# A change to a kernel

A Trainium2 kernel in raw Bass. Each change is traced through the code before it is run; then its result is given, and at the end why.

## The inputs

From the reference program:

~~~python
kernel_name = 'mk_recurrent_d2_jaxref_r4_bf0de0'
~~~

The reference program's inputs, by name, type and shape:

~~~text
L0_attn_x: float32 [4, 2048, 256]
L0_attn_Wqkv: float32 [768, 256]
L0_attn_Wout: float32 [256, 256]
L0_ffn_weight_fp8: float32 [256, 256]
L0_ffn_bias: float32 [256]
L0_ffn_input_scale: float32 [1]
L0_ffn_weight_scale: float32 [1]
L1_attn_wq: float32 [256, 256]
L1_attn_bq: float32 [256]
L1_attn_wk: float32 [256, 256]
L1_attn_bk: float32 [256]
L1_attn_wv: float32 [256, 256]
L1_attn_bv: float32 [256]
L1_attn_wo: float32 [256, 256]
L1_attn_bo: float32 [256]
L1_ffn_wg: float32 [256, 8]
L1_ffn_w1: float32 [8, 256, 1024]
L1_ffn_b1: float32 [8, 1024]
L1_ffn_w2: float32 [8, 1024, 256]
L1_ffn_b2: float32 [8, 256]
~~~

## The kernel

This version passes the check below. Parts that the changes do not touch are left out, as marked.

~~~python
from contextlib import ExitStack
import numpy as np
import concourse.bass as bass
from concourse import mybir
ALU = mybir.AluOpType
ACT = mybir.ActivationFunctionType
AX = mybir.AxisListType.X
F32 = mybir.dt.float32
BF16 = mybir.dt.bfloat16
F8 = mybir.dt.float8e4
I32 = mybir.dt.int32
U32 = mybir.dt.uint32
P = 128
B, M, D = 4, 2048, 256
T = B * M
H, HD = 16, 16
SEG, DIL, BLK = 512, 8, 64
NSEG = T // SEG
SPB = M // SEG
KN = SEG // DIL
NBLK = SEG // BLK
DC = D // P
TT = SEG // P
NT = T // P
E, TOPK, HID = 8, 2, 1024
CAP = TOPK * ((T + E - 1) // E)
NSLOT = E * CAP
SCALE = HD ** -0.5
LN_EPS = 1e-5
DEN_EPS = 1e-10
FP8_MAX = 448.0
G = 4
NG = H // G
NGROUPS = B * NG
NQT = M // P
HW = 32
PIECE = 3
STACK = 6 * HD
ROWS = STACK + PIECE
Q_PIECES = (0, 0, 1, 0, 1, 2)
K_PIECES = (0, 1, 0, 2, 1, 0)
RSQRT_MAGIC = 0x5F3759DF
LOWEST = -3.0e38
MASKED = -1.0e30
class Events:
    def __init__(self, nc, ctx, prefix, counts, dma, bare=()):
        self.bare = bare
        self.k, self.unit, self.sem = {}, {}, {}
        for name, k in counts.items():
            self.k[name], self.unit[name] = k, 16 if name in dma else 1
            self.sem[name] = ctx.enter_context(nc.semaphore(f"{prefix}_{name}"))
    def start(self, e):
        for name, s in self.sem.items():
            if name not in self.bare:
                e.sem_inc(s, self.unit[name])
    def at(self, name, n, j):
        return (n * self.k[name] + j + (name not in self.bare)) * self.unit[name]
    def wait(self, e, name, n, j):
        e.wait_ge(self.sem[name], self.at(name, n, j))
    def done(self, ins, name):
        return ins.then_inc(self.sem[name], self.unit[name])
class Steps:
    def __init__(self, e, sem, base, ev=None):
        self.e, self.sem, self.base, self.n, self.ev = e, sem, base, 0, ev
        self.last = None
    def step(self, n):
        self.at, self.seen = n, {}
    def then(self, ins):
        self.n += 1
        self.last = self.sem, self.base + self.n
        return ins.then_inc(self.sem, 1)
    def mark(self, ins, name):
        self.seen[name] = self.seen.get(name, 0) + 1
        self.last = self.ev.sem[name], self.ev.at(name, self.at, self.seen[name])
        return self.ev.done(ins, name)
    def settle(self, passed=None):
        self.e.wait_ge(*self.last)
        if passed is not None:
            self.e.sem_inc(passed, 1)
def layers_phase(nc, io, dram):
    with ExitStack() as ctx:
        def sb(name, shape, dt=F32):
            return ctx.enter_context(nc.sbuf_tensor("a_" + name, shape, dt))
        def ps(name, shape, dt=F32):
            return ctx.enter_context(nc.psum_tensor("a_" + name, shape, dt))
# ... lines 86 to 118 left out
        kbd = sb("kbd", [P, DC, H // DC, KN])
        vbd = sb("vbd", [P, H // 2, 2 * HW])
        keymax = sb("keymax", [P, 2, NBLK])
        shifted = sb("shifted", [P, 2, SEG])
# ... lines 123 to 136 left out
        piece = [sb(f"piece{i}", [P, 2, 2, SEG], BF16) for i in range(PIECE)]
        v32 = sb("v32", [P, TT, H, HW])
        logit = sb("logit", [P, TT, E])
        tb = ps("tb", [P, DC, SEG])
        pb = ps("pb", [P, 2, SEG])
        kv = ps("kv", [P, SEG])
        sc = ps("sc", [P, 2, SEG])
        ob = ps("ob", [P, SEG])
        NP0 = H // 2
        counts = dict(
            var=1, rstd=1, xn=1, tr=1, trc=2, q=1, qc=1, kv=1, kvc=1, ff=2, ffc=2, quant=1,
            s=NP0, shift=NP0, wexp=NP0, pv=NP0, oc=4, ot=4, norm=4, ytr=1, ytc=2,
            so=2, sog=2, ez=2, gate=1, x1=1, x1_out=1,
            var1=1, rstd1=1, xn1=1, xn1_out=1, tr1=1, tr1c=2, pj=2, pjc=4, rot=1, p1=1, p2=1, p3=1,
            qk_out=12, vj=4, vjc=4, v_out=NG, l_out=1)
        counts.update(x_in0=1, x_in1=1)
        ev = Events(nc, ctx, "a", counts, {"x_in0", "x_in1", "x1_out", "xn1_out", "qk_out", "v_out", "l_out"})
        consts = ctx.enter_context(nc.semaphore("a_consts"))
        ready = ctx.enter_context(nc.semaphore("a_ready"))
        passed = ctx.enter_context(nc.semaphore("a_passed"))
        dve_step = ctx.enter_context(nc.semaphore("a_dve_step"))
        setup_step = ctx.enter_context(nc.semaphore("a_setup_step"))
        NCONST = 13
        pool_step = ctx.enter_context(nc.semaphore("a_pool_step"))
        DVE_STEPS = 228
        POOL_STEPS = SPB * 2 * (3 * 4 - 1)
        with nc.Block() as block:
            @block.sync
            def _(sp):
# ... lines 166 to 178 left out
                ]
                assert len(loads) == NCONST
                for out, in_ in loads:
                    sp.dma_start(out, in_).then_inc(consts, 16)
                with sp.Fori(0, B) as b:
                    for c in range(SPB):
                        n = b * SPB + c
                        for ahead in range(c if c == 0 else c + 1, min(c + 2, SPB)):
                            ev.wait(sp, "x1", n, 0)
                            src = io["x"][bass.ds(b, 1), ahead * SEG:(ahead + 1) * SEG, :]
# ... lines 189 to 210 left out
            def _(pool):
                with pool.Fori(0, B) as b:
                    ps_ = Steps(pool, pool_step, b * POOL_STEPS, ev)
                    ps_.last = ev.sem["rstd1"], ev.at("rstd1", b * SPB, 0)
                    for c in range(SPB):
                        n = b * SPB + c
                        ps_.step(n)
                        for var, rs, i in (("var", "rstd", 0), ("var1", "rstd1", 1)):
# ... lines 219 to 221 left out
                            for step in range(3):
                                start = seed[:, i].bitcast(F32) if step == 0 else root
                                ps_.then(pool.tensor_tensor(tmp, start, start, ALU.mult))
                                ps_.settle()
# ... lines 226 to 236 left out
            def _(pe):
                pe.wait_ge(consts, 16 * NCONST)
                pe.wait_ge(ready, 1)
                with pe.Fori(0, B) as b:
                    for c in range(SPB):
# ... lines 242 to 256 left out
                        for m in range(DC):
                            for k in range(DC):
                                pe.matmul(kv[:, m * KN:(m + 1) * KN], wqkv0[:, k, D + m * P:D + (m + 1) * P],
                                          xnT[:, k, ::DIL], start=(k == 0), stop=(k == DC - 1))
                        for half in range(2):
                            for k in range(DC):
                                last = pe.matmul(kv[half * KN:(half + 1) * KN, D:2 * D], xnT[:, k, ::DIL],
                                                 wqkv0[:, k, 2 * D:3 * D], start=(k == 0), stop=(k == DC - 1))
                        ev.done(last, "kv")
                        ev.wait(pe, "kvc", n, 1)
                        ev.wait(pe, "qc", n, 1)
                        def values(p):
                            ev.wait(pe, "wexp", n, p + 1)
                            if p % 2 == 0:
                                ev.wait(pe, "oc", n, p // 2)
                            r = (p % 2) * 2 * HW
                            ev.done(pe.matmul(ob[r:r + 2 * HW, :], vbd[:, p, :], wexp[:, p % 2, :],
                                              start=True, stop=True), "pv")
                        def turn(g):
                            ev.wait(pe, "oc", n, g + 1)
                            ev.wait(pe, "norm", n, g)
                            for t in range(TT):
                                last = pe.transpose(kv[:, t * P:(t + 1) * P], oT[:, g % 2, t * P:(t + 1) * P], ident[:])
                            ev.done(last, "ot")
                        for p in range(NP0 + 1):
                            if p < NP0:
                                m, a = p // (NP0 // DC), 2 * (p % (NP0 // DC))
                                ev.wait(pe, "shift", n, max(p - 1, 0))
                                ev.done(pe.matmul(sc[:, p % 2, :], kbd[:, m, a:a + 2, :].rearrange("p a k -> p (a k)"),
                                                  qT[:, m, :], start=True, stop=True), "s")
                            if 1 <= p <= NP0:
                                values(p - 1)
                            if p >= 3 and p % 2 == 1:
                                turn((p - 3) // 2)
                        turn(3)
                        ev.wait(pe, "quant", n, 1)
                        for f in range(2):
# ... lines 294 to 322 left out
                        for m in range(2):
                            if m == 0:
                                ev.wait(pe, "ffc", n, 2)
                            else:
                                ev.wait(pe, "pjc", n, 2)
                            for f in range(2):
# ... lines 329 to 344 left out
            def _(act):
                act.wait_ge(consts, 16 * NCONST)
                act.wait_ge(ready, 1)
                with act.Fori(0, B) as b:
                    for c in range(SPB):
# ... lines 350 to 356 left out
                        ev.done(act.activation(qT[:].rearrange("p k t -> p (k t)"), pb[:].rearrange("p k t -> p (k t)"),
                                               ACT.Copy), "qc")
                        def out_copy(g):
                            ev.wait(act, "pv", n, 2 * g + 2)
                            ev.wait(act, "ot", n, max(g - 1, 0))
                            ev.done(act.activation(oT[:, g % 2, :], ob[:], ACT.Copy), "oc")
                        for p in range(NP0):
                            ev.wait(act, "shift", n, p + 1)
                            ev.wait(act, "pv", n, max(p - 1, 0))
                            ev.done(act.activation(wexp[:, p % 2, :], shifted[:, p % 2, :], ACT.Exp, scale=SCALE), "wexp")
                            if p % 2 == 1:
                                out_copy(p // 2)
                        ev.wait(act, "ytr", n, 1)
                        ev.wait(act, "so", n, 0)
# ... lines 371 to 392 left out
            def _(dve):
# ... lines 394 to 409 left out
                setup.then(dve.memset(vbd[0:KN, :, HD:HD + 1], 1.0))
                setup.then(dve.memset(vbd[KN:P, :, HW + HD:HW + HD + 1], 1.0))
                setup.settle()
                dve.sem_inc(ready, 1)
                with dve.Fori(0, B) as b:
                    st = Steps(dve, dve_step, b * DVE_STEPS, ev)
                    st.last = ev.sem["vjc"], ev.at("vjc", b * SPB, 0)
                    def norm_tokens(src, dst, i, n, var, rs, done):
                        for t in range(TT):
# ... lines 419 to 435 left out
                    for c in range(SPB):
# ... lines 437 to 443 left out
                        ev.wait(dve, "kv", n, 1)
                        ev.wait(dve, "pv", n, 0)
                        for m in range(DC):
                            st.then(dve.tensor_tensor(
# ... lines 448 to 450 left out
                        st.then(dve.tensor_copy(vbd[0:KN, :, 0:HD], heads[0:KN, :, 0, :]))
                        st.mark((dve.tensor_copy(vbd[KN:P, :, HW:HW + HD], heads[KN:P, :, 1, :])), "kvc")
                        def normalise(g):
                            ev.wait(dve, "ot", n, g + 1)
                            turned = kv[:].rearrange("p (t h w) -> p t h w", t=TT, w=HW)
                            st.then(dve.tensor_scalar(den[:], turned[:, :, :, HD], DEN_EPS, None, ALU.add))
                            st.settle()
                            st.then(dve.reciprocal(rden[:], den[:]))
                            st.settle()
                            if g == 0:
                                ev.wait(dve, "ytr", n, 0)
                            out = y[:, :, g * G * HD:(g + 1) * G * HD].rearrange("p t (h d) -> p t h d", d=HD)
                            st.mark((dve.tensor_tensor(
                                out, turned[:, :, :, 0:HD], rden[:].unsqueeze(3).to_broadcast([P, TT, G, HD]),
                                ALU.mult)), "norm")
                        for p in range(NP0):
# ... lines 467 to 474 left out
                            if p == 0:
# ... lines 476 to 491 left out
                                st.mark((dve.copy_predicated(xq[:], is_big[:], doubled[:])), "quant")
                            if p >= 3 and p % 2 == 1:
                                normalise((p - 3) // 2)
                        normalise(3)
                        for f in range(2):
                            ev.wait(dve, "ff", n, f + 1)
# ... lines 498 to 549 left out
def route_phase(nc, io, dram, keep):
    with ExitStack() as ctx:
        def sb(name, shape, dt=F32):
            return ctx.enter_context(nc.sbuf_tensor("r_" + name, shape, dt))
        def sem(name):
            return ctx.enter_context(nc.semaphore("r_" + name))
        KT = TOPK * NT
        before = sb("before", [P, P], BF16)
# ... lines 558 to 578 left out
        inside = ctx.enter_context(nc.psum_tensor("r_inside", [P, KT * E], F32))
        totals = ctx.enter_context(nc.psum_tensor("r_totals", [P, KT * E], F32))
# ... lines 581 to 583 left out
        with nc.Block() as block:
            @block.sync
            def _(sp):
                for out, in_ in ((before[:], io["c_before"]), (ones[:], io["c_ones"][:, 0:P]),
                                 (expert[:], io["c_expert"]), (spill[:], io["c_spill"]),
                                 (keep["token"][:], io["c_token"]),
                                 (logit[:], dram["logits"].rearrange("(t p) e -> p t e", p=P))):
                    sp.dma_start(out, in_).then_inc(loads, 16)
                sp.wait_ge(zeroed, 1)
                sp.dma_start(dram["table"][0:NSLOT, :].rearrange("(p f) o -> p (f o)", p=P), zero[:]).then_inc(table_zero, 16)
                sp.wait_ge(table_zero, 16)
            @block.tensor
            def _(pe):
                pe.wait_ge(hots, 1)
                for out, w in ((inside, before), (totals, ones)):
                    for f in range(2):
                        cols = slice(f * 512, (f + 1) * 512)
                        last = pe.matmul(out[:, cols], w[:], hotb[:, cols], start=True, stop=True)
                last.then_inc(prefix, 1)
            @block.scalar
            def _(act):
                act.wait_ge(shifted, 1)
                act.activation(score[:], logit[:], ACT.Exp).then_inc(weights, 1)
            @block.vector
            def _(dve):
                steps = [0]
                def then(ins):
                    steps[0] += 1
                    ins.then_inc(step, 1)
                    dve.wait_ge(step, steps[0])
                wide = lambda a: a.unsqueeze(2).to_broadcast([P, NT, E])
                ids = expert[:].unsqueeze(1).to_broadcast([P, NT, E])
# ... lines 616 to 624 left out
                for k in range(TOPK):
                    s = score if k == 0 else rest
                    then(dve.tensor_reduce(best[:, k], s[:], AX, ALU.max))
                    then(dve.tensor_tensor(below[:], s[:], wide(best[:, k]), ALU.is_lt))
# ... lines 629 to 662 left out
def attend_phase(nc, io, dram, keep):
    with ExitStack() as ctx:
        def sb(name, shape, dt=F32):
            return ctx.enter_context(nc.sbuf_tensor("at_" + name, shape, dt))
        def ps(name, shape, dt=F32):
            return ctx.enter_context(nc.psum_tensor("at_" + name, shape, dt))
        NBUF, NE = 3, 2 * G
# ... lines 670 to 674 left out
        ks = sb("ks", [ROWS, NBUF, G, M], BF16)
        vs = sb("vs", [P, NBUF, NQT, G * HW])
        ex = sb("ex", [P, NE, 2 * SEG])
        part = sb("part", [P, G * NQT, SPB])
        negmax = sb("negmax", [P, G * NQT])
# ... lines 680 to 687 left out
        st = ps("st", [P, 2, 2 * SEG])
        ob = ps("ob", [P, SEG])
        misc = ps("misc", [P, SEG])
        steps = []
        for qc in range(SPB):
            first = TT * qc
            for j in range(0, first, 2):
                steps.append((qc, [(j, 0, SEG), (j + 1, SEG, SEG)]))
            steps.append((qc, [(first, 0, SEG), (first + 1, SEG, SEG - P), (first + 3, 2 * SEG - P, P)]))
            steps.append((qc, [(first + 2, 0, SEG - 2 * P)]))
        NS = len(steps)
        NU = NS * G
        last_of = [max(s for s in range(NS) if steps[s][0] == qc) for qc in range(SPB)]
        chunks = [(h, qt, ch) for h in range(G) for qt in range(NQT) for ch in range(qt // TT + 1)]
        NC = len(chunks)
        PER = NC // NU
        assert PER * NU == NC
        counts = dict(s1=NC, mx=NC, neg=1, negT=1, mT=1, m_in=PIECE, st=NU, ex=NU, pv=NS, oc=SPB, ot=SPB,
                      norm=SPB, y_out0=SPB // 2, y_out1=SPB // 2, rden=SPB)
        for i in range(NBUF):
            counts[f"in{i}"] = 1
        NLOAD = 2 * 12 + 2
        ev = Events(nc, ctx, "at", counts, {"m_in", "y_out0", "y_out1"})
        for i in range(NBUF):
            ev.unit[f"in{i}"] = 16 * NLOAD
        consts = ctx.enter_context(nc.semaphore("at_consts"))
        ready = ctx.enter_context(nc.semaphore("at_ready"))
        passed = ctx.enter_context(nc.semaphore("at_passed"))
        setup = ctx.enter_context(nc.semaphore("at_setup"))
        mstep = ctx.enter_context(nc.semaphore("at_mstep"))
        scat_copy = ctx.enter_context(nc.semaphore("at_scat_copy"))
        scattered = ctx.enter_context(nc.semaphore("at_scattered"))
        def group_loop(e, body):
            with e.Fori(0, (NGROUPS - 1) // NBUF) as i:
                for r in range(NBUF):
                    body(i * NBUF + r, r, i, True)
            body(NGROUPS - 1, (NGROUPS - 1) % NBUF, (NGROUPS - 1) // NBUF, False)
        def turn_of(g_const, i, r):
            return i + r // NBUF
        with nc.Block() as block:
            @block.sync
            def _(sp):
# ... lines 730 to 736 left out
                def load(g, r):
                    for m, rows, pieces in ((0, qs, Q_PIECES), (1, ks, K_PIECES)):
                        for s, i in enumerate(pieces):
                            for f in range(2):
                                at = s * HD + f * (HD // 2)
                                src = dram["qk"][m, g, i, f, :, :].rearrange("o (h j) t -> j (o h) t", j=HD // 2)
                                sp.dma_start(rows[at:at + HD // 2, r], src).then_inc(ev.sem[f"in{r}"], 16)
                    for f in range(2):
                        src = dram["v"][g, f * (M // 2):(f + 1) * (M // 2), :].rearrange("o (t p) w -> p (o t) w", p=P)
                        sp.dma_start(vs[:, r, f * (NQT // 2):(f + 1) * (NQT // 2)], src).then_inc(ev.sem[f"in{r}"], 16)
                def maxima(g, r):
                    ev.wait(sp, "mT", g, 1)
                    for i in range(PIECE):
                        dst = qs[STACK + i:STACK + i + 1, r].rearrange("o h (t p) -> o (h t) p", p=P)
                        ev.done(sp.dma_start(dst, mT[:, i, :]), "m_in")
                def group(g, r, more):
                    for qc in range(SPB):
                        ev.wait(sp, "norm", g, qc + 1)
                        dst = dram["y"][bass.ds(g, 1), qc * SEG:(qc + 1) * SEG, :]
                        ev.done(sp.dma_start(dst.rearrange("o (t p) d -> p (o t) d", p=P), yout[:, qc % 2]), f"y_out{qc % 2}")
                load(slice(0, 1), 0)
                load(slice(1, 2), 1)
                maxima(0, 0)
                def turn(i, loads):
                    for r in range(NBUF):
                        g = i * NBUF + r
                        if r < loads:
                            ev.wait(sp, "pv", g, 0)
                            sp.sem_inc(passed, 1)
                            load(bass.ds(g + 2, 1), (r + 2) % NBUF)
                        group(g, r, True)
                        maxima(g + 1, (r + 1) % NBUF)
                NTURN = (NGROUPS - 1) // NBUF
                with sp.Fori(0, NTURN - 1) as i:
                    turn(i, NBUF)
                turn(NTURN - 1, NBUF - 1)
                group(NGROUPS - 1, 0, False)
                for k in range(2):
                    sp.wait_ge(ev.sem[f"y_out{k}"], 16 * (NGROUPS * SPB // 2 + 1))
            @block.gpsimd
            def _(pool):
                pool.wait_ge(ready, 1)
                def scatter(i):
                    pool.tensor_copy(idx[:], keep["dest"][:, :, bass.ds(i, 1)].rearrange("p k o -> p (k o)")).then_inc(scat_copy, 1)
                    pool.tensor_copy(tok[:, 0:1], keep["token"][:, bass.ds(i, 1)]).then_inc(scat_copy, 1)
                    pool.wait_ge(scat_copy, 2 * i + 2)
                    pool.sem_inc(passed, 1)
                    for k in range(TOPK):
                        pool.indirect_dma_start(
                            out=dram["table"], out_offset=bass.IndirectOffsetOnAxis(ap=idx[:, k:k + 1], axis=0),
                            in_=tok[:, 0:1], in_offset=None).then_inc(scattered, 16)
                scatter(0)
                with pool.Fori(1, NT) as i:
                    pool.wait_ge(scattered, 16 * TOPK * i)
                    pool.sem_inc(passed, 1)
                    scatter(i)
                pool.wait_ge(scattered, 16 * TOPK * NT)
            @block.tensor
            def _(pe):
                pe.wait_ge(consts, 16 * (4 + 2 * NBUF))
                pe.wait_ge(ready, 1)
                def row_scores(g, r, n):
                    h, qt, ch = chunks[n]
                    w = min(SEG, (qt + 1) * P - ch * SEG)
                    diag = ch == qt // TT
                    ev.wait(pe, "mx", g, max(n - 1, 0))
                    out = p1[:, n % 2, 0:w]
                    last = pe.matmul(out, qs[0:STACK, r, h, qt * P:(qt + 1) * P], ks[0:STACK, r, h, ch * SEG:ch * SEG + w],
                                     start=True, stop=not diag)
                    if diag:
                        last = pe.matmul(out[:, w - P:w], identb[:], mask_q[:], start=False, stop=True)
                    ev.done(last, "s1")
                def turn_maxima(g):
                    ev.wait(pe, "neg", g, 1)
                    pe.sem_inc(passed, 1)
                    ev.done(pe.transpose(misc[0:G * NQT, 0:P], negmax[:], ident[:]), "negT")
                def key_scores(g, r, u):
                    s, h = u // G, u % G
                    qc, tiles = steps[s]
                    ev.wait(pe, "ex", g, max(u - 1, 0))
                    for kt, at, w in tiles:
                        diag = kt >= TT * qc
                        out = st[:, u % 2, at:at + w]
                        q0 = (qc + 1) * SEG - w
                        last = pe.matmul(out, ks[:, r, h, kt * P:(kt + 1) * P], qs[:, r, h, q0:q0 + w],
                                         start=True, stop=not diag)
                        if diag:
                            last = pe.matmul(out[:, 0:P], identb[:], mask_k[:], start=False, stop=True)
                    ev.done(last, "st")
                def values(g, r, s):
                    qc, tiles = steps[s]
                    ev.wait(pe, "ex", g, G * s + G)
                    if s == 0 or steps[s - 1][0] != qc:
                        ev.wait(pe, "oc", g, qc)
                    for kt, at, w in tiles:
                        for h in range(G):
                            last = pe.matmul(ob[h * HW:(h + 1) * HW, SEG - w:SEG], vs[:, r, kt, h * HW:(h + 1) * HW],
                                             ex[:, (G * s + h) % NE, at:at + w], start=(kt == 0),
                                             stop=(s == last_of[qc] and kt == tiles[-1][0]),
                                             skip_group_check=True)
                    ev.done(last, "pv")
                def turn(g, qc):
                    ev.wait(pe, "oc", g, qc + 1)
                    ev.wait(pe, "norm", g, qc)
                    for t in range(TT):
                        last = pe.transpose(misc[:, t * P:(t + 1) * P], osb[:, t * P:(t + 1) * P], ident[:])
                    ev.done(last, "ot")
                def group(g, r, i, more):
                    ev.wait(pe, "m_in", g, PIECE)
                    if more:
                        ev.wait(pe, f"in{(r + 1) % NBUF}", i + (r + 1) // NBUF, 1)
                    for u in range(NU):
                        s, h = u // G, u % G
                        key_scores(g, r, u)
                        if more:
                            for n in range(PER * u, PER * (u + 1)):
                                row_scores(g + 1, (r + 1) % NBUF, n)
                        if h == 1 and s >= 1:
                            values(g, r, s - 1)
                        if h == 3 and s >= 1 and s - 1 in last_of:
                            turn(g, last_of.index(s - 1))
                    values(g, r, NS - 1)
                    turn(g, SPB - 1)
                    if more:
                        ev.wait(pe, "norm", g, SPB)
                        turn_maxima(g + 1)
                ev.wait(pe, "in0", 0, 1)
                for n in range(NC):
                    row_scores(0, 0, n)
                turn_maxima(0)
                group_loop(pe, group)
            @block.scalar
            def _(act):
                act.wait_ge(ready, 1)
                def out_copy(g, qc):
                    ev.wait(act, "pv", g, last_of[qc] + 1)
                    ev.wait(act, "ot", g, qc)
                    ev.done(act.activation(osb[:], ob[:], ACT.Copy), "oc")
                def group(g, r, i, more):
                    for u in range(NU):
                        s, h = u // G, u % G
                        width = steps[s][1][-1][1] + steps[s][1][-1][2]
                        ev.wait(act, "st", g, u + 1)
                        if s >= 2:
                            ev.wait(act, "pv", g, s - 1)
                        elif h == 0 and s == 0:
                            ev.wait(act, "pv", g, 0)
                        ev.done(act.activation(ex[:, u % NE, 0:width], st[:, u % 2, 0:width], ACT.Exp, scale=SCALE), "ex")
                        if h == 1 and s >= 1 and s - 1 in last_of:
                            out_copy(g, last_of.index(s - 1))
                    out_copy(g, SPB - 1)
                group_loop(act, group)
            @block.vector
            def _(dve):
                ev.start(dve)
                dve.memset(part[:], LOWEST).then_inc(setup, 1)
                dve.wait_ge(setup, 1)
                dve.sem_inc(ready, 1)
                def chunk_max(g, n):
                    h, qt, ch = chunks[n]
                    w = min(SEG, (qt + 1) * P - ch * SEG)
                    ev.wait(dve, "s1", g, n + 1)
                    at = h * NQT + qt
                    ev.done(dve.tensor_reduce(part[:, at, ch:ch + 1], p1[:, n % 2, 0:w], AX, ALU.max), "mx")
                def negate(g):
                    ev.wait(dve, "mx", g, NC)
                    dve.tensor_reduce(negmax[:], part[:], AX, ALU.max).then_inc(mstep, 1)
                    dve.wait_ge(mstep, 4 * g + 1)
                    ev.done(dve.tensor_scalar(negmax[:], negmax[:], -1.0, None, ALU.mult), "neg")
                def split(g):
                    ev.wait(dve, "negT", g, 1)
                    ev.wait(dve, "m_in", g, 0)
                    src = misc[0:G * NQT, 0:P]
                    dve.tensor_copy(mT[:, 0], src).then_inc(mstep, 1)
                    dve.wait_ge(mstep, 4 * g + 2)
                    dve.tensor_tensor(restT[:], src, mT[:, 0], ALU.subtract).then_inc(mstep, 1)
                    dve.wait_ge(mstep, 4 * g + 3)
                    dve.tensor_copy(mT[:, 1], restT[:]).then_inc(mstep, 1)
                    dve.wait_ge(mstep, 4 * g + 4)
                    ev.done(dve.tensor_tensor(mT[:, 2], restT[:], mT[:, 1], ALU.subtract), "mT")
                def normalise(g, qc):
                    ev.wait(dve, "ot", g, qc + 1)
                    turned = misc[:].rearrange("p (t h w) -> p t h w", t=TT, w=HW)
                    ev.wait(dve, f"y_out{qc % 2}", g, qc // 2)
                    ev.done(dve.reciprocal(rden[:], turned[:, :, :, HD]), "rden")
                    ev.wait(dve, "rden", g, qc + 1)
                    out = yout[:, qc % 2].rearrange("p t (h d) -> p t h d", d=HD)
                    ev.done(dve.tensor_tensor(out, turned[:, :, :, 0:HD], rden[:].unsqueeze(3).to_broadcast([P, TT, G, HD]),
                                              ALU.mult), "norm")
                def group(g, r, i, more):
                    for u in range(NU):
                        s, h = u // G, u % G
                        if more:
                            for n in range(PER * u, PER * (u + 1)):
                                chunk_max(g + 1, n)
                        if h == 3 and s >= 1 and s - 1 in last_of:
                            normalise(g, last_of.index(s - 1))
                    if more:
                        negate(g + 1)
                    normalise(g, SPB - 1)
                    if more:
                        split(g + 1)
                for n in range(NC):
                    chunk_max(0, n)
                negate(0)
                split(0)
                group_loop(dve, group)
def experts_phase(nc, io, dram):
    with ExitStack() as ctx:
        def sb(name, shape, dt=F32):
            return ctx.enter_context(nc.sbuf_tensor("e_" + name, shape, dt))
        def ps(name, shape, dt=F32):
            return ctx.enter_context(nc.psum_tensor("e_" + name, shape, dt))
        HC = HID // P
        NCH = CAP // SEG
        ident = sb("ident", [P, P])
        b1 = sb("b1", [P, E, HC])
        b2 = sb("b2", [P, E, D])
        w1 = sb("w1", [P, 2, DC, HID])
        w2 = sb("w2", [P, 2, HC, D])
        table = sb("table", [P, 2, CAP // P], I32)
        xg = sb("xg", [P, 2, TT, D])
        xT = sb("xT", [P, 2, DC, SEG])
        hT = sb("hT", [P, 2, HC, SEG])
        og = sb("og", [P, 2, TT, D])
        b2now = sb("b2now", [P, 2, D])
        b1now = sb("b1now", [P, 2, HC])
        tb = ps("tb", [P, DC, SEG])
        hb = ps("hb", [P, 2, SEG])
        ob = ps("ob", [P, 2, SEG])
        TURN = 2 * NCH
        counts = dict(tr=1, trc=DC, h=HC, relu=HC // 2, relu2=HC // 2, o=TT, oc=TT, out0=1, out1=1)
        ev = Events(nc, ctx, "e", counts, {"out0", "out1"})
        wev = Events(nc, ctx, "ew", dict(w0=2, w1=2, t0=1, t1=1, now=4, g0=TT, g1=TT), {"w0", "w1", "t0", "t1", "g0", "g1"}, {"g0", "g1"})
        consts = ctx.enter_context(nc.semaphore("e_consts"))
        ready = ctx.enter_context(nc.semaphore("e_ready"))
        passed = ctx.enter_context(nc.semaphore("e_passed"))
        with nc.Block() as block:
            @block.sync
            def _(sp):
                for out, in_ in ((ident[:], io["c_ident"]), (b1[:], io["b1T"]), (b2[:], io["b2"].partition_broadcast(P))):
                    sp.dma_start(out, in_).then_inc(consts, 16)
                sp.wait_ge(ready, 1)
                def load(i, u, chunks_before):
                    ev.wait(sp, "o", chunks_before, 0)
                    sp.sem_inc(passed, 1)
                    e = bass.ds(2 * i + u, 1)
                    wev.done(sp.dma_start(table[:, u], dram["table"][bass.ds((2 * i + u) * CAP, CAP), :].rearrange("(p c) o -> p (c o)", p=P)), f"t{u}")
                    wev.done(sp.dma_start(w1[:, u], io["w1"][e].rearrange("o (k p) h -> p (o k) h", p=P)), f"w{u}")
                    wev.done(sp.dma_start(w2[:, u], io["w2"][e].rearrange("o (k p) d -> p (o k) d", p=P)), f"w{u}")
                with sp.Fori(0, E // 2) as i:
                    for u in range(2):
                        load(i, u, i * TURN + u * NCH - NCH if u else i * TURN)
                    for u in range(2):
                        for q in range(NCH):
                            n = i * TURN + u * NCH + q
                            ev.wait(sp, "oc", n, TT)
                            sp.sem_inc(passed, 1)
                            rows = dram["eo"][bass.ds((2 * i + u) * CAP, CAP), :].rearrange("(p c) d -> p c d", p=P)
                            ev.done(sp.dma_start(rows[:, q * TT:(q + 1) * TT, :], og[:, q % 2]), f"out{q % 2}")
                for k in range(2):
                    sp.wait_ge(ev.sem[f"out{k}"], 16 * (E * NCH // 2 + 1))
            @block.gpsimd
            def _(pool):
                pool.wait_ge(ready, 1)
                with pool.Fori(0, E // 2) as i:
                    for u in range(2):
                        wev.wait(pool, f"t{u}", i, 1)
                        for q in range(NCH):
                            n = i * TURN + u * NCH + q
                            ev.wait(pool, "tr", n - 1 if u or q else n, 0)
                            pool.sem_inc(passed, 1)
                            for t in range(TT):
                                c = q * TT + t
                                pool.indirect_dma_start(
                                    out=xg[:, q % 2, t, :], out_offset=None, in_=dram["xn1"],
                                    in_offset=bass.IndirectOffsetOnAxis(ap=table[:, u, c:c + 1], axis=0)
                                ).then_inc(wev.sem[f"g{q % 2}"], 16)
            @block.tensor
            def _(pe):
                pe.wait_ge(consts, 48)
                pe.wait_ge(ready, 1)
                def turn(i, c):
                    n = i * TURN + c
                    wev.wait(pe, f"g{c % 2}", i * (TURN // 2) + c // 2, TT)
                    ev.wait(pe, "trc", n, 0)
                    for k in range(DC):
                        for t in range(TT):
                            last = pe.transpose(tb[:, k, t * P:(t + 1) * P], xg[:, c % 2, t, k * P:(k + 1) * P], ident[:])
                    ev.done(last, "tr")
                with pe.Fori(0, E // 2) as i:
                    turn(i, 0)
                    for c in range(TURN):
                        n = i * TURN + c
# ... lines 1031 to 1040 left out
                        if c < TURN - 1:
                            turn(i, c + 1)
                        ev.wait(pe, "relu", n, HC // 2)
                        ev.wait(pe, "relu2", n, HC // 2)
                        for t in range(TT):
                            ev.wait(pe, "oc", n, max(t - 1, 0))
                            for m in range(HC):
                                last = pe.matmul(ob[:, t % 2, 0:D], hT[:, c % 2, m, t * P:(t + 1) * P], w2[:, u, m, :],
                                                 start=(m == 0), stop=(m == HC - 1))
                            ev.done(last, "o")
# ... lines 1051 to 1070 left out
            def _(dve):
# ... lines 1072 to 1075 left out
                with dve.Fori(0, E // 2) as i:
                    for c in range(TURN):
# ... lines 1078 to 1091 left out
                        for t in range(TT):
                            ev.wait(dve, "o", n, t + 1)
                            if t == 0:
                                ev.wait(dve, f"out{c % 2}", i * (TURN // 2) + c // 2, 0)
                            ev.done(dve.tensor_tensor(og[:, c % 2, t, :], ob[:, t % 2, 0:D], b2now[:, u], ALU.add), "oc")
def combine_phase(nc, io, dram, keep, out):
    with ExitStack() as ctx:
        def sb(name, shape, dt=F32):
            return ctx.enter_context(nc.sbuf_tensor("f_" + name, shape, dt))
        def ps(name, shape, dt=F32):
            return ctx.enter_context(nc.psum_tensor("f_" + name, shape, dt))
# ... lines 1103 to 1119 left out
        ev = Events(nc, ctx, "f", dict(slot=2, tr=1, trc=DC, so=2, sb=2, z=1, th=1, res=1), set())
        par = Events(nc, ctx, "fp", inputs, set(inputs), {"rows0", "rows1"})
        consts = ctx.enter_context(nc.semaphore("f_consts"))
        ready = ctx.enter_context(nc.semaphore("f_ready"))
        passed = ctx.enter_context(nc.semaphore("f_passed"))
        dve_step = ctx.enter_context(nc.semaphore("f_dve_step"))
        DVE_STEPS = SPB * 9
        out_rows = out.rearrange("b m d -> (b m) d")
        with nc.Block() as block:
            @block.sync
            def _(sp):
# ... lines 1131 to 1134 left out
                with sp.Fori(0, B) as b:
                    for c in range(SPB):
                        n = b * SPB + c
                        for ahead in range(c if c == 0 else c + 1, min(c + 2, SPB)):
                            ev.wait(sp, "res", n, 0)
                            k = ahead % 2
# ... lines 1141 to 1150 left out
            def _(pool):
                pool.wait_ge(ready, 1)
                with pool.Fori(0, B) as b:
                    for c in range(SPB):
                        n = b * SPB + c
                        ev.wait(pool, "slot", n, 2)
                        ev.wait(pool, "z", n - 1 if c else n, 0)
                        pool.sem_inc(passed, 1)
                        for k in range(TOPK):
# ... lines 1160 to 1187 left out
            def _(act):
                act.wait_ge(ready, 1)
                with act.Fori(0, B) as b:
                    for c in range(SPB):
                        n = b * SPB + c
                        ev.wait(act, "tr", n, 1)
                        ev.wait(act, "so", n, 0)
                        for k in range(DC):
                            ev.done(act.activation(yT[:, k, :], tb[:, k, :], ACT.Copy), "trc")
                        ev.wait(act, "z", n, 1)
                        ev.wait(act, "res", n, 0)
                        ev.done(act.activation(th[:], z[:], ACT.Tanh, scale=0.5), "th")
            @block.vector
            def _(dve):
# ... lines 1202 to 1205 left out
                with dve.Fori(0, B) as b:
                    st = Steps(dve, dve_step, b * DVE_STEPS, ev)
                    st.last = ev.sem["res"], ev.at("res", b * SPB, 0)
                    def places(c):
                        cols = bass.ds(b * (M // P) + c * TT, TT)
                        n = b * SPB + c
                        ev.wait(dve, "z", n - 1 if c else n, 0)
                        dve.sem_inc(passed, 1)
                        ev.done(dve.tensor_copy(slot[:, c % 2], keep["slot"][:, :, cols]), "slot")
                        ev.done(dve.tensor_copy(gate[:, c % 2], keep["gate"][:, :, cols]), "slot")
                    places(0)
                    for c in range(SPB):
# ... lines 1218 to 1228 left out
                        for t in range(TT):
                            last = dve.scalar_tensor_tensor(out=z[:, t], in0=rows[:, k, 0, t], scalar=gate[:, k, 0, t:t + 1],
                                                            in1=s[:, t], op0=ALU.mult, op1=ALU.add)
                            st.mark(last, "z") if t == TT - 1 else st.then(last)
                        st.settle()
                        for f in range(2):
# ... lines 1235 to 1247 left out
def build(nc, io, out):
    with ExitStack() as ctx:
        dram = {name: nc.dram_tensor("s_" + name, shape, dt, kind="Internal").ap() for name, shape, dt in SCRATCH}
        keep = {name: ctx.enter_context(nc.sbuf_tensor("keep_" + name, shape, dt)) for name, shape, dt in (
            ("slot", [P, TOPK, NT], I32), ("dest", [P, TOPK, NT], I32), ("gate", [P, TOPK, NT], F32),
            ("token", [P, NT], I32))}
        layers_phase(nc, io, dram)
        route_phase(nc, io, dram, keep)
        attend_phase(nc, io, dram, keep)
        experts_phase(nc, io, dram)
        combine_phase(nc, io, dram, keep, out)
SCRATCH = [
    ("x1", (T, D), F32), ("xn1", (T, D), F32), ("qk", (2, NGROUPS, PIECE, 2, G * HD // 2, M), BF16),
    ("v", (NGROUPS, M, G * HW), F32), ("logits", (T, E), F32), ("table", (NSLOT + TOPK * T, 1), I32),
    ("y", (NGROUPS, M, G * HD), F32), ("eo", (NSLOT, D), F32),
]
def constants():
# ... lines 1265 to 1269 left out
    return {
# ... lines 1271 to 1278 left out
        "c_expert": np.tile(np.arange(E, dtype=np.float32), (P, 1)),
# ... lines 1280 to 1282 left out
def layout(a):
    t = lambda w: np.ascontiguousarray(np.asarray(w).T)
    pairs = lambda w: np.asarray(w).reshape(H, HD // 2, 2, -1).transpose(2, 0, 1, 3).reshape(D, -1)
    bias = lambda v: pairs(np.asarray(v)[:, None]).reshape(2, P)
    return {
        "x": np.asarray(a["L0_attn_x"]),
        "wqkv0T": t(a["L0_attn_Wqkv"]), "wout0T": t(a["L0_attn_Wout"]), "wfT": t(a["L0_ffn_weight_fp8"]),
# ... lines 1290 to 1299 left out
def kernel(**inputs):
    import concourse.bacc as _bacc
    from concourse.bass_utils import run_bass_kernel_spmd as _run
    arrays = {**layout(inputs), **constants()}
    nc = _bacc.Bacc("TRN2", target_bir_lowering=False, num_devices=1)
    io = {name: nc.dram_tensor(name, a.shape, mybir.dt.from_np(a.dtype), kind="ExternalInput").ap()
          for name, a in arrays.items()}
    out = nc.dram_tensor("out", (B, M, D), F32, kind="ExternalOutput").ap()
    build(nc, io, out)
    r = _run(nc, [arrays], core_ids=[0])
    return r.results[0]["out"]
~~~

## The check

Each version is built for the chip and then run in the instruction-level simulator with its race detector on. The run must end, and the outputs must be finite and agree with the reference within bounds. A version can fail by a data race, a semaphore race, a deadlock, NaN or inf, wrong values, a read of memory that it has not written, or a refusal by the build. The simulator fills memory that was never written with NaN and refuses most reads of bytes that still belong to an earlier tile.

## Change 1, to the kernel above

~~~diff
--- before.py
+++ after.py
@@ -823,18 +823,21 @@
                         if diag:
                             last = pe.matmul(out[:, 0:P], identb[:], mask_k[:], start=False, stop=True)
                     ev.done(last, "st")
-                def values(g, r, s):
+                def values(g, r, s, half):
                     qc, tiles = steps[s]
-                    ev.wait(pe, "ex", g, G * s + G)
-                    if s == 0 or steps[s - 1][0] != qc:
-                        ev.wait(pe, "oc", g, qc)
-                    for kt, at, w in tiles:
+                    if half == 0:
+                        ev.wait(pe, "ex", g, G * s + G)
+                        if s == 0 or steps[s - 1][0] != qc:
+                            ev.wait(pe, "oc", g, qc)
+                    cut = (len(tiles) + 1) // 2
+                    for kt, at, w in tiles[:cut] if half == 0 else tiles[cut:]:
                         for h in range(G):
                             last = pe.matmul(ob[h * HW:(h + 1) * HW, SEG - w:SEG], vs[:, r, kt, h * HW:(h + 1) * HW],
                                              ex[:, (G * s + h) % NE, at:at + w], start=(kt == 0),
                                              stop=(s == last_of[qc] and kt == tiles[-1][0]),
                                              skip_group_check=True)
-                    ev.done(last, "pv")
+                    if half == (len(tiles) > 1):
+                        ev.done(last, "pv")
                 def turn(g, qc):
                     ev.wait(pe, "oc", g, qc + 1)
                     ev.wait(pe, "norm", g, qc)
@@ -847,15 +850,17 @@
                         ev.wait(pe, f"in{(r + 1) % NBUF}", i + (r + 1) // NBUF, 1)
                     for u in range(NU):
                         s, h = u // G, u % G
-                        key_scores(g, r, u)
-                        if more:
-                            for n in range(PER * u, PER * (u + 1)):
+                        for n in range(PER * u, PER * (u + 1)):
+                            if n == PER * u + 1:
+                                key_scores(g, r, u)
+                            if more:
                                 row_scores(g + 1, (r + 1) % NBUF, n)
-                        if h == 1 and s >= 1:
-                            values(g, r, s - 1)
-                        if h == 3 and s >= 1 and s - 1 in last_of:
-                            turn(g, last_of.index(s - 1))
-                    values(g, r, NS - 1)
+                        if h % 2 == 1 and s >= 1:
+                            values(g, r, s - 1, h // 2)
+                        if h == 2 and s >= 2 and s - 2 in last_of:
+                            turn(g, last_of.index(s - 2))
+                    for half in range(2):
+                        values(g, r, NS - 1, half)
                     turn(g, SPB - 1)
                     if more:
                         ev.wait(pe, "norm", g, SPB)
@@ -882,8 +887,8 @@
                         elif h == 0 and s == 0:
                             ev.wait(act, "pv", g, 0)
                         ev.done(act.activation(ex[:, u % NE, 0:width], st[:, u % 2, 0:width], ACT.Exp, scale=SCALE), "ex")
-                        if h == 1 and s >= 1 and s - 1 in last_of:
-                            out_copy(g, last_of.index(s - 1))
+                        if h == 0 and s >= 2 and s - 2 in last_of:
+                            out_copy(g, last_of.index(s - 2))
                     out_copy(g, SPB - 1)
                 group_loop(act, group)
             @block.vector
@@ -929,8 +934,8 @@
                         if more:
                             for n in range(PER * u, PER * (u + 1)):
                                 chunk_max(g + 1, n)
-                        if h == 3 and s >= 1 and s - 1 in last_of:
-                            normalise(g, last_of.index(s - 1))
+                        if h == 3 and s >= 2 and s - 2 in last_of:
+                            normalise(g, last_of.index(s - 2))
                     if more:
                         negate(g + 1)
                     normalise(g, SPB - 1)
~~~

### Trace

1. Hunks in order.
 - `values` gains `half`. The `ex` and `oc` waits go under `half == 0`, `tiles` is cut in two, and `pv` is marked only when `half == (len(tiles) > 1)`. It touches PSUM `ob`, SBUF `ex` and `vs`, and semaphores `ex`, `oc`, `pv`.
 - In PE `group`, `key_scores` moves between the unit's two `row_scores` calls, `values` runs at h=1 and h=3, and `turn` moves to h=2 with `s - 2`. It touches `st`, `p1`, `ob`, `misc`.
 - In ACT `group`, `out_copy` moves from h=1 with `s - 1` to h=0 with `s - 2`. It touches `ob`, `osb`, `oc`.
 - In DVE `group`, `normalise` stays at h=3 but uses `s - 2`. It touches `misc`, `rden`, `yout`.

2. Numbers. The schedule loop gives qc=0: s0 (tiles 0, 1, 3), s1 (tile 2). qc=1 is s2..s5, qc=2 is s6..s11, qc=3 is s12..s19. So NS=20, NU=80, `last_of = [1, 5, 11, 19]`. Chunks are 4·(4+8+12+16)=160, so PER=2. Of the step lengths, s1, s5, s11, s19 have one tile; s0, s4, s10, s18 have three; the rest have two.

3. Is every tile multiplied once and `pv` marked once per step?
 - Length 1: cut=1, so half 0 takes the tile; `0 == False` holds and marks. Half 1 has an empty slice, `1 == False` fails, and the unbound `last` is never touched.
 - Length 2: cut=1, one tile each; half 1 marks since `1 == True`.
 - Length 3: cut=2, two tiles then one; half 1 marks.
 - `h // 2` gives 0 at h=1 and 1 at h=3, for s-1 from 0 to 18; the closing loop does s19 in both halves.
 
 That makes 20 marks, equal to `pv=NS`, in step order.

4. Does `key_scores` still run for every unit, including the final group? The loop is `for n in range(PER * u, PER * (u + 1))`, two values, and `n == PER * u + 1` is met at the second. The test is outside `if more`, so the last group also gets it once per unit. PE order becomes row 2u, key u, row 2u+1.

5. Do the row/key waits make a cycle?
 - Row n waits `mx` for n-1 maxima, so chunks up to n-2. At u=14, row 28 needs chunk 26, which DVE does at its unit 13; row 29 needs chunk 27.
 - Key u waits `ex` for u-1, so exps up to u-2. ACT exp u needs key u, issued earlier.
 - At u=0, row 0 of g+1 waits for all maxima of group g, done before `negate(g)`. Key 0 waits for the previous group's exps, done before its last values.
 
 Each wait names work issued earlier on PE. `p1[:, n % 2]` and `st[:, u % 2]` keep their reuse guards, because those waits lie inside the moved functions.

6. Are the first reads of a group covered? The group opens with waits on `m_in` and `in{r+1}` before any unit. Row scores of g+1 read only `qs[0:STACK]`, the newly loaded slot; key scores of g read slot r, including the rows covered by `m_in`. The loads of slot r were waited for in the preceding group, or by `ev.wait(pe, "in0", 0, 1)`. PE executes those waits earlier in its stream, so the move does not lose them.

7. Are `ex` slots overwritten too early, now that `pv` arrives at h=3? Step s reuses the slots of s-2, and ACT waits `ev.wait(act, "pv", g, s - 1)`, which covers steps 0 to s-2. For s=2 it needs pv of s0, marked on PE at u=7; exp 8 needs key 8, issued at u=8. No cycle: PE at u=7 needs `ex` only up to 4, taken at u=5 for s0. Half 1 of s0 reads `ex` columns without a fresh wait, but half 0 waited for all four exps and the pv guard keeps them intact until half 1 ends. The mark sits on the last matmul, and by the Trainium skill's TensorE page matmuls start and complete in program order, so it covers half 0 too.

8. First `ob` handover.
 - PE: values(1, 0) at u=9 marks pv 2; values(1, 1) at u=11 is empty.
 - ACT: at u=12 (s=3, h=0), after exp 12, `out_copy(0)` waits pv 2 and the former `ot`.
 - PE: the next write of `ob` is values(2, 0) at u=13, which waits `oc` 1 since `steps[1][0] != 1`.
 
 Does ACT reach the copy? Exp 12 needs key 12 (issued at PE u=12) and pv 2. It does, so PE proceeds, and PE write and ACT read of the `ob` bank stay ordered. The PSUM page's collision rule is respected.

9. Middle and last handovers. s5: values(5,0) at u=25, copy at u=28, values(6,0) at u=29 waits `oc` 2. s11: marked at u=49, copy at u=52, values(12,0) at u=53 waits `oc` 3. s19: `s - 2 = 19` would need s=21, so only the tail handles it: values(19), `out_copy(3)`, `turn(3)`, `normalise(3)`. The next group's values(0,0) waits `oc` at index 0 of g+1, which is all four copies of g.

10. Does splitting disturb accumulation? `start=(kt == 0)` occurs only at the first tile of each qc; each h writes its own 32-partition quadrant of `ob`. The PSUM page makes a clear local to one bank and the quadrants written. Key and row matmuls now between the halves go to `st` and `p1`, separate full-bank tensors. (`p1`'s declaration is left out; its slots are indexed as before.) The tile order within a qc is unchanged, so sums are too.

11. `turn` and `normalise`. `turn(0)` on PE is at u=14, after values(2,0) at u=13; it reads `osb`, not `ob`, and waits `oc` 1. DVE `normalise(0)` at u=15 comes after chunks 30 and 31. Could it stall PE before `ot`? `ot` is issued at u=14, needing only maxima through 27, so no. Rows 30 to 33 need chunks up to 31, before normalise; row 34 needs chunk 32, after it, and normalise depends on nothing further from PE beyond `ot`. Its `y_out` wait depends on SP stores, which wait on earlier `norm`s.
 `osb` reuse: `out_copy(1)` waits `ot` 1. `misc` reuse: `turn(1)` waits `norm` 1, and turn_maxima waits `norm` SPB. `turn(0)` of the next group follows the `m_in` wait, hence `split`. These close.

12. SP's loads. `ev.wait(sp, "pv", g, 0)` means all 20 marks of g-1. The last is values(19, 0), after key 79 and row 159, so no PE read of the reused slot remains. `values(19, 1)` is empty.

13. Weighing. No new operand, buffer or semaphore appears, and counts match their constants. The riskiest access is the delayed ACT read of `ob` against values(2,0) a unit later, closed by `ev.wait(pe, "oc", g, qc)` in half 0. Nothing open was found; the forecast is that it passes.

Verdict before the run: it passes the check (chance of passing: 95 in 100).

### Result

The version passed the check.

## Why change 1 passed

A near version deadlocked:

~~~text
DeadlockException: Deadlock detected!
simulate(): machine quiescent with 23 timeline(s) still parked — deadlock:
  Core 0: PE waits for ACT, ACT waits for PE.
  The program has branches, so an instruction said to be still to come may never run.
  Core 0: PE is stuck at I-4950 (Matmult, kernel.py:836): at_oc (Sem169) is 1 and must be >= 2. ACT I-9461 (Activation, kernel.py:880) would add 1, but comes 2 instructions after I-9454, where ACT is stuck; 15 more instructions would add to it.
[cut]
~~~

From that version to this one:

~~~diff
--- before.py
+++ after.py
@@ -824,19 +824,18 @@
                             last = pe.matmul(out[:, 0:P], identb[:], mask_k[:], start=False, stop=True)
                     ev.done(last, "st")
-                def values(g, r, s, tile):
+                def values(g, r, s, half):
                     qc, tiles = steps[s]
-                    if tile >= len(tiles):
-                        return
-                    kt, at, w = tiles[tile]
-                    if tile == 0:
+                    if half == 0:
                         ev.wait(pe, "ex", g, G * s + G)
                         if s == 0 or steps[s - 1][0] != qc:
                             ev.wait(pe, "oc", g, qc)
-                    for h in range(G):
-                        last = pe.matmul(ob[h * HW:(h + 1) * HW, SEG - w:SEG], vs[:, r, kt, h * HW:(h + 1) * HW],
-                                         ex[:, (G * s + h) % NE, at:at + w], start=(kt == 0),
-                                         stop=(s == last_of[qc] and kt == tiles[-1][0]),
-                                         skip_group_check=True)
-                    if tile == len(tiles) - 1:
+                    cut = (len(tiles) + 1) // 2
+                    for kt, at, w in tiles[:cut] if half == 0 else tiles[cut:]:
+                        for h in range(G):
+                            last = pe.matmul(ob[h * HW:(h + 1) * HW, SEG - w:SEG], vs[:, r, kt, h * HW:(h + 1) * HW],
+                                             ex[:, (G * s + h) % NE, at:at + w], start=(kt == 0),
+                                             stop=(s == last_of[qc] and kt == tiles[-1][0]),
+                                             skip_group_check=True)
+                    if half == (len(tiles) > 1):
                         ev.done(last, "pv")
                 def turn(g, qc):
@@ -861,6 +860,6 @@
                         if h == 2 and s >= 2 and s - 2 in last_of:
                             turn(g, last_of.index(s - 2))
-                    for tile in range(2):
-                        values(g, r, NS - 1, tile)
+                    for half in range(2):
+                        values(g, r, NS - 1, half)
                     turn(g, SPB - 1)
                     if more:
~~~

The riskiest place is the split of a three-tile step. `steps` gives s0, s4, s10 and s18 three tiles, but `values` is called only twice per step, with `h // 2` equal to 0 or 1. The line `cut = (len(tiles) + 1) // 2` with `tiles[:cut] if half == 0 else tiles[cut:]` covers all three as two plus one, and `half == (len(tiles) > 1)` marks `pv` once per step, 20 in all.

The near version passed a tile index. Tile 2 was never issued, and `if tile == len(tiles) - 1` was never met for s0, so its `pv` mark was lost. After s1 the count of marks is 1. ACT's exp at u=12 (s=3) waits for 2 marks, as does `out_copy(0)`. That fits the message: `at_oc` is 1 from `start`, PE's values(2) needs 2, and the copy that would add it follows the instruction where ACT is stuck. I-9454 is likely that exp; the message does not name its semaphore. The lost tile would also drop products from `ob` (not run).

The deciding rule comes from the code: each step must increment `pv` once, as `pv=NS` and the waits assume. The handover itself holds through `ev.wait(pe, "oc", g, qc)` in half 0.

On a chip. No chip run of this version is shown, and a pass in the simulator leaves that open.

The trace in hindsight. The forecast was right. Step 3 decided it, with lengths one, two and three counted against both halves; steps 8 and 9 recount correctly.

Step 7 is false in "PE at u=7 needs `ex` only up to 4": `key_scores` at u=7 also waits for 6 exps of the group. These were requested from keys issued earlier, so no cycle follows.

Step 6 is false in "read only `qs[0:STACK]`": the same matmul reads `ks[0:STACK]`, and diagonal chunks read `identb` and `mask_q`. The slot wait and the constants wait cover these.

Step 10 rested partly on `p1`, whose declaration is left out, and said so. The pass settles for the simulator the doubts over cycles and over `misc` and `osb` reuse.

To carry over. When a loop over a list is split among a fixed number of calls, check the longest list: every element must be issued, and the completion mark must be reached exactly once for each length.
